# A change to a kernel

A Trainium2 kernel in raw Bass. Each change is traced through the code before it is run; then its result is given, and at the end why.

## The kernel

This version passes the check below. Parts that the changes do not touch are left out, as marked.

~~~python
from contextlib import ExitStack
import numpy as np
import concourse.bass as bass
from concourse import mybir
F32 = mybir.dt.float32
F32R = mybir.dt.float32r
I32 = mybir.dt.int32
I16 = mybir.dt.int16
BF16 = mybir.dt.bfloat16
ALU = mybir.AluOpType
ACT = mybir.ActivationFunctionType
AX = mybir.AxisListType
P = 128
# ... lines 14 to 19 left out
PAIR = 2
# ... lines 21 to 24 left out
class Shapes:
    def __init__(self, x, tok_w, wq, patterns, process_w, process_v, output_w):
        self.images, self.chans, self.height, self.width = x.shape
        self.dim, patch_dim = tok_w.shape
        self.patch = 16
        assert patch_dim == self.chans * self.patch ** 2
        self.rows = self.height // self.patch
        self.cols = self.width // self.patch
        self.tokens = self.rows * self.cols
        self.tile = self.tokens // 2
        self.ptok = PAIR * self.tokens
# ... lines 36 to 38 left out
        self.n_in = patterns.shape[0]
        self.in_tiles = self.n_in // P
        self.n_proc, self.d_pv = process_v.shape
        self.n_out = output_w.shape[0]
# ... lines 43 to 45 left out
        assert self.ptok <= 512 and self.tile <= P and self.halves == 2
class Weights:
    def __init__(self, nc, kept, ctx, s):
        def sb(name, shape, dt):
            return ctx.enter_context(nc.sbuf_tensor(name, shape, dt))
# ... lines 51 to 58 left out
class Pixels:
    SLOTS = 6
    QUARTER = 32
    def __init__(self, nc, ctx, s, x):
# ... lines 63 to 66 left out
        assert PAIR * s.rows <= self.QUARTER and s.patch == 4 * P // self.QUARTER
    def slot(self, j, c):
        return j * self.s.chans + c
    def pad(self, eng):
        s, used = self.s, PAIR * self.s.rows
# ... lines 72 to 74 left out
        for g in range(4):
            at = g * self.QUARTER + used
            eng.dma_start(self.raw[at:at + spare].rearrange("p s h i w j -> p (s h i w j)"), some).then_inc(self.pad_in, 16)
    def load(self, sp, p, j, c):
        s, slot = self.s, self.slot(j, c)
        for n in range(PAIR):
            at = p * PAIR + n
            img = self.x[at:at + 1] if isinstance(p, int) else self.x[bass.ds(at, 1)]
            rows = img[:, c].rearrange("n (r h g i) w -> g r (n h) (i w)", h=2, g=4, i=2)
            for g in range(4):
                first = g * self.QUARTER + n * s.rows
                sp.dma_start(self.raw[first:first + s.rows, slot].rearrange("r h i w j -> r h (i w j)"),
                             rows[g]).then_inc(self.raw_in[slot], 16)
def prepare(nc, s, w, loaded_pixels, tok_w, tok_b, pos, mats, patterns):
    with ExitStack() as ctx:
        def sb(name, shape, dt=F32):
            return ctx.enter_context(nc.sbuf_tensor(name, shape, dt))
        def sem(name):
            return ctx.enter_context(nc.semaphore(name))
# ... lines 94 to 99 left out
        tok_in, pat_in, bias_in = sem("tok_in"), sem("pat_in"), sem("bias_in")
        mats_in = [sem(f"{n}_in") for n in "qkvuo"]
        consts = sem("consts_made")
        summed, averaged, centred = sem("rows_summed"), sem("rows_averaged"), sem("weights_centred")
        turned = sem("weights_turned")
        high = sem("weights_high")
        low = sem("weights_low")
# ... lines 107 to 113 left out
        for m in range(5):
            for d in range(s.halves):
                dst = w.wo if m == 4 else w.qkvu
                at = 0 if m == 4 else m * s.dim
                groups.append(("mat", [mat_nat[:, m, e, d * P:(d + 1) * P] for e in range(s.halves)],
                               [t[:, d, at:at + s.dim] for t in dst]))
# ... lines 120 to 125 left out
        def _(sp):
            sp.dma_start(tok_nat[:], tok_w.rearrange("(e p) k -> p e k", p=P)).then_inc(tok_in, 16)
            for m in range(5):
                sp.dma_start(mat_nat[:, m], mats[m].rearrange("(e p) d -> p e d", p=P)).then_inc(mats_in[m], 16)
            for j in range(2):
                for c in range(s.chans):
                    loaded_pixels.load(sp, j, j, c)
            sp.dma_start(pat_nat[:], patterns.rearrange("(t p) d -> p t d", p=P)).then_inc(pat_in, 16)
        @block.scalar
        def _(act):
# ... lines 136 to 139 left out
            for n, (_, src, (hi, _)) in enumerate(groups):
                act.wait_ge(turned, n + 1)
                act.activation(hi, banks[n % 4][:, 0:P * len(src)], ACT.Copy).then_inc(high, 1)
# ... lines 143 to 158 left out
        def _(dve):
# ... lines 160 to 170 left out
            dve.tensor_tensor(w.bias[:], bias_nat[:, 0], bias_nat[:, 1], ALU.add)
            for n, (_, src, (hi, lo)) in enumerate(groups):
# ... lines 173 to 175 left out
        def _(pe):
            pe.wait_ge(consts, 5)
            for n, (kind, src, _) in enumerate(groups):
# ... lines 179 to 189 left out
                for e, piece in enumerate(src):
                    last = pe.transpose(banks[n % 4][:, e * P:(e + 1) * P], piece, w.ident[:])
                last.then_inc(turned, 1)
def tower(nc, s, w, loaded_pixels, h2_dram):
    with ExitStack() as ctx:
        def sb(name, shape, dt=F32):
            return ctx.enter_context(nc.sbuf_tensor(name, shape, dt))
        def sem(name):
            return ctx.enter_context(nc.semaphore(name))
        T, D, T2 = s.tile, s.dim, s.ptok
        HALF_W = s.cols // 2
        CHANS, QUARTER = s.chans, Pixels.QUARTER
        FFN_BANKS = 4
        FFN = s.in_tiles
        HEADS = D // s.head
# ... lines 205 to 209 left out
        h = sb("h", [T, PAIR, 2, D])
        h2 = sb("h2", [T, 2, PAIR, 2, D])
        q_t = sb("q_t", [P, s.halves, T2])
        k = sb("k", [T, PAIR, 2, D])
        v = sb("v", [T, PAIR, 2, D])
        gate = sb("gate", [T, PAIR, 2, D])
        work = sb("work", [T, PAIR, 2, D])
# ... lines 217 to 233 left out
        h2_stored = [sem(f"h2_stored{n}") for n in range(2)]
        tok_done, h_turned = sem("tok_done"), sem("h_turned")
        q_done, kvu_done, kv_done = sem("q_done"), sem("kvu_done"), sem("kv_done")
        heads_done, g_turned, wo_done = sem("heads_done"), sem("g_turned"), sem("wo_done")
        x2_turned, ffn_done = sem("x2_turned"), sem("ffn_done")
        patch_high, h_t_made, h_copied, q_made = sem("patch_high"), sem("h_t_made"), sem("h_copied"), sem("q_made")
        k_made, tanh_made, squares_made = sem("k_made"), sem("tanh_made"), sem("squares_made")
        g_high, x2_high, gelu_done = sem("g_high"), sem("x2_high"), sem("gelu_done")
        pixels_turned, newton_step, scale_made = sem("pixels_turned"), sem("newton_step"), sem("scale_made")
        patch_low, h_low, stats_made, moments_made = sem("patch_low"), sem("h_low"), sem("stats_made"), sem("moments_made")
        v_made, gate_made, kv_masked, head_sq_made = sem("v_made"), sem("gate_made"), sem("kv_masked"), sem("head_sq_made")
        heads_gated, g_made, g_low, h2_made = sem("heads_gated"), sem("g_made"), sem("g_low"), sem("h2_made")
        x2_made, x2_low, sums_kept = sem("x2_made"), sem("x2_low"), sem("sums_kept")
        pool_step, rstd_made, rstd2_made = sem("pool_step"), sem("rstd_made"), sem("rstd2_made")
        def turned_pixels(ks):
            return pixels[:, ks, :, 0:PAIR * s.rows].rearrange("p w (n r) -> p n w r", n=PAIR)
        def patch_part(part, j, ks):
            return part[:, j, ks].rearrange("p (n w r) -> p n w r", n=PAIR, w=s.cols)
        TOK, TURN_H, X2 = (1, 3), (2, 3), (0, 1)
        def tok_cols(img, t):
            at = img * s.tokens + t * T
            return slice(at, at + T)
# ... lines 256 to 258 left out
        waited = {e.engine: sem(f"waited_{n}") for n, e in (("pe", nc.tensor), ("dve", nc.vector), ("pool", nc.gpsimd))}
# ... lines 260 to 263 left out
        for kind, count in (("f", FFN), ("o", CHANS), ("b", s.ksubs)):
            assert [n for what, n in ORDER if what == kind] == list(range(count))
        LAST = s.pairs - 1
        def run_pair(steps, i, j, before=True, after=True, later=True):
# ... lines 268 to 302 left out
        def since(eng, semaphore, value):
            if not isinstance(value, int) or value > 0:
                eng.wait_ge(semaphore, value)
        def apart(eng, semaphore, value, other=None, other_value=0):
            if other is not None:
# ... lines 308 to 311 left out
        def _(sp):
            def load(p, j):
                for c in range(CHANS):
                    sp.wait_ge(pixels_turned, CHANS * (p - 2) + c + 1)
                    loaded_pixels.load(sp, p, j, c)
            def store(i, j):
                p = 2 * i + j
                sp.wait_ge(h2_made, 2 * p + 2)
                for n in range(PAIR):
                    at = p * PAIR + n
                    img = h2_dram[at:at + 1] if isinstance(i, int) else h2_dram[bass.ds(at, 1)]
                    for t in range(2):
                        sp.dma_start(img.rearrange("n (r g w) d -> g w r (n d)", g=2, w=HALF_W)[t],
# ... lines 325 to 327 left out
            with sp.Fori(0, s.quads - 2) as i:
# ... lines 329 to 334 left out
            for j in range(2):
                sp.wait_ge(h2_stored[j], 16 * 2 * PAIR * s.quads)
        @block.tensor
        def _(pe):
# ... lines 339 to 353 left out
            def turn_h(i, j):
                p = 2 * i + j
                pe.wait_ge(h_t_made, 2 * p + 2)
                for img in range(PAIR):
                    since(pe, h2_made, 2 * p - 1 + img)
                    for t in range(2):
                        for m in range(s.halves):
                            last = pe.transpose(gb[2 + img][0:T, t * D + m * P:t * D + (m + 1) * P],
# ... lines 362 to 375 left out
            def kvu_proj(i, j, n):
# ... lines 377 to 383 left out
                at = (1 + mat) * D
                for t in range(2):
                    n = 0
                    for d in range(s.halves):
                        for a, b in passes(*h_ts, *w.qkvu):
                            last = pe.matmul(gb[bank][0:T, t * D:(t + 1) * D], a[:, d, tok_cols(img, t)],
                                             b[:, d, at:at + D], start=n == 0, stop=n == 3 * s.halves - 1)
                            n += 1
                last.then_inc(kvu_done, 1)
            def kv_prod(i, j, _):
# ... lines 394 to 396 left out
                for img in range(PAIR):
                    for m in range(s.halves):
                        at = (img * s.halves + m) * P
                        for t in range(2):
                            last = pe.matmul(gb[1][:, at:at + P], k[:, img, t, m * P:(m + 1) * P],
                                             v[:, img, t, m * P:(m + 1) * P], start=t == 0, stop=t == 1)
                last.then_inc(kv_done, 1)
            def heads(i, j, _):
                p = 2 * i + j
                pe.wait_ge(kv_masked, p + 1)
                for img in range(PAIR):
                    if img == 1:
                        pe.wait_ge(gate_made, 2 * p + 1)
                    for t in range(2):
                        for m in range(s.halves):
                            last = pe.matmul(gb[(2, 0)[img]][0:T, t * D + m * P:t * D + (m + 1) * P],
                                             q_t[:, m, tok_cols(img, t)], kv[:, img, m, :], start=True, stop=True)
                    last.then_inc(heads_done, 1)
            def turn_tokens(p, made, turned, banks, free):
                pe.wait_ge(made, 2 * p + 2)
                for m in range(s.halves):
                    if free is not None:
# ... lines 419 to 424 left out
            def turn_g(i, j, _):
                p = 2 * i + j
                is_last = isinstance(p, int) and p == s.pairs - 1
                turn_tokens(p, g_made, g_turned, TOK, None if is_last else h_t_made)
            def wo(i, j, _):
                p = 2 * i + j
                pe.wait_ge(g_low, 2 * p + 2)
                for img in range(PAIR):
                    for t in range(2):
                        n = 0
                        for d in range(s.halves):
                            for a, b in passes(*g_ts, *w.wo):
                                last = pe.matmul(gb[TURN_H[img]][0:T, t * D:(t + 1) * D], a[:, d, tok_cols(img, t)],
# ... lines 438 to 457 left out
        def _(act):
            def split_pixels(p, j, ks):
# ... lines 460 to 462 left out
                act.activation(patch_part(patch[0], j, ks), turned_pixels(ks), ACT.Copy).then_inc(patch_high, 1)
# ... lines 464 to 471 left out
            def copy_h(i, j):
                p = 2 * i + j
                since(act, h2_made, 2 * p)
                for img in range(PAIR):
                    act.wait_ge(h_turned, 2 * p + img + 1)
                    act.activation(flat(h[:, img]), gb[2 + img][0:T, :], ACT.Copy).then_inc(h_copied, 1)
# ... lines 478 to 483 left out
            def k_relu_or_tanh(i, j, n):
# ... lines 485 to 491 left out
                if mat == 2:
# ... lines 493 to 495 left out
                    for t in range(2):
                        last = act.activation(gate[:, img, t], gb[(0, 3)[img]][0:T, t * D:(t + 1) * D], ACT.Tanh,
                                              scale=rstd_half[:, 2 * img + t:2 * img + t + 1])
                    last.then_inc(tanh_made, 1)
            def squares(i, j, _):
                p = 2 * i + j
                since(act, x2_turned, 2 * p)
                for img in range(PAIR):
                    act.wait_ge(heads_done, 2 * p + img + 1)
                    for t in range(2):
                        last = act.activation(work[:, img, t], gb[(2, 0)[img]][0:T, t * D:(t + 1) * D], ACT.Square,
                                              scale=rstd[:, 0, 2 * img + t:2 * img + t + 1])
                    last.then_inc(squares_made, 1)
            def high(p, turned, used, per, banks, dst, made):
                since(act, used, per * p)
                for m in range(s.halves):
                    act.wait_ge(turned, 2 * p + m + 1)
                    act.activation(dst[:, m], gb[banks[m]][:, 0:T2], ACT.Copy).then_inc(made, 1)
            def gelu(p, par, f):
# ... lines 515 to 517 left out
                for img in range(PAIR):
                    cols = fb[f % FFN_BANKS][:, img * s.tokens:(img + 1) * s.tokens]
                    at = img * FFN + f
                    last = act.activation(cols, cols, ACT.Gelu, accum_out=gelu_sum[:, par, at:at + 1])
# ... lines 522 to 529 left out
        def _(dve):
            def turn_pixels(p, j, c):
                slot = loaded_pixels.slot(j, c)
                if isinstance(p, int) and p == 0 and c == 0:
# ... lines 534 to 536 left out
                dve.wait_ge(raw_in[slot], 16 * 4 * PAIR * (p // 2 + 1) if isinstance(p, int) else 16 * 4 * PAIR // 2 * (p - j + 2))
# ... lines 538 to 565 left out
            def v_or_gate(i, j, n):
                p = 2 * i + j
                img, mat = divmod(n, 3)
                if mat == 1:
# ... lines 570 to 572 left out
                    dve.tensor_tensor(v[:, img], gb[(3, 2)[img]][0:T, :].rearrange("p (t d) -> p t d", t=2),
                                      rstd_sq[:, 2 * img:2 * img + 2].unsqueeze(2).to_broadcast([T, 2, D]),
                                      ALU.mult).then_inc(v_made, 1)
                if mat == 2:
                    dve.wait_ge(tanh_made, 2 * p + img + 1)
                    dve.scalar_tensor_tensor(flat(gate[:, img]), flat(gate[:, img]), 1.0, gb[(0, 3)[img]][0:T, :],
                                             ALU.add, ALU.mult).then_inc(gate_made, 1)
            def mask_kv(i, j, _):
# ... lines 581 to 584 left out
                dve.tensor_tensor(kv[:].rearrange("p i m d -> p (i m) d"),
                                  gb[1][:].rearrange("p (n d) -> p n d", n=n),
                                  w.head_mask[:].unsqueeze(1).to_broadcast([P, n, P]), ALU.mult).then_inc(kv_masked, 1)
            def head_scales(p):
# ... lines 589 to 597 left out
                after(dve.tensor_scalar(y.bitcast(I32), x.bitcast(I32), -0.5, float(0x5F3759DF), ALU.mult, ALU.add))
                for _ in range(3):
                    after(dve.tensor_tensor(xy, x, y, ALU.mult))
                    after(dve.scalar_tensor_tensor(xy, xy, -0.5, y, ALU.mult, ALU.mult))
                    after(dve.scalar_tensor_tensor(y, xy, 1.5, y, ALU.add, ALU.mult))
                by_tile = head_scale[:].rearrange("t i (g h) -> t (i g) h", g=2)
                dve.tensor_tensor(by_tile, by_tile, rstd_sq_half[:].unsqueeze(2).to_broadcast([T, 2 * PAIR, HEADS]),
                                  ALU.mult).then_inc(scale_made, 1)
                assert steps == NEWTON_STEPS
            def norm_and_gate(i, j, _):
# ... lines 608 to 617 left out
                for img in range(PAIR):
                    dve.tensor_tensor(work[:, img].rearrange("p t (h d) -> p (t h) d", d=s.head),
                                      gate[:, img].rearrange("p t (h d) -> p (t h) d", d=s.head),
                                      head_scale[:, img].unsqueeze(2).to_broadcast([T, 2 * HEADS, s.head]),
# ... lines 622 to 627 left out
            def residual(i, j, _):
# ... lines 629 to 631 left out
                for img in range(PAIR):
                    dve.wait_ge(wo_done, 2 * p + img + 1)
                    dve.tensor_tensor(flat(h2[:, j, img]), flat(h[:, img]), gb[TURN_H[img]][0:T, :],
                                      ALU.add).then_inc(h2_made, 1)
# ... lines 636 to 649 left out
            def keep_sums(p, par, _):
                dve.wait_ge(gelu_done, FFN * (p + 1))
                imgs = slice(p * PAIR, (p + 1) * PAIR) if isinstance(p, int) else bass.ds(p * PAIR, PAIR)
# ... lines 653 to 661 left out
        def _(pool):
# ... lines 663 to 665 left out
            def power(p, which, n):
                pool.tensor_scalar(rstd[:, which], moments[:, which, :, 1], LN_EPS, None,
                                   ALU.add).then_inc(pool_step, 1)
# ... lines 669 to 675 left out
                pool.tensor_scalar(rstd_half[:], rstd[:, 0], 0.5, None, ALU.mult)
                pool.tensor_tensor(rstd_sq[:], rstd[:, 0], rstd[:, 0], ALU.mult).then_inc(pool_step, 1)
                apart(pool, pool_step, STEPS * p + 4)
                pool.tensor_scalar(rstd_sq_half[:], rstd_sq[:], 0.5, None, ALU.mult).then_inc(rstd_made, 1)
            def rstd_of_h2(i, j, _):
                p = 2 * i + j
                apart(pool, moments_made, 2 * p + 2, x2_made, 2 * p)
                power(p, 1, 5).then_inc(rstd2_made, 1)
            run_all(pool, {
                "turn_h": rstd_of_h, "wo": rstd_of_h2,
            })
def route(nc, s, w, process_w, process_v, output_w, output_p, search_steps, h2_dram, out):
    with ExitStack() as ctx:
        def sb(name, shape, dt=F32):
            return ctx.enter_context(nc.sbuf_tensor(name, shape, dt))
        def sem(name):
            return ctx.enter_context(nc.semaphore(name))
        B, D = s.images, s.dim
        IN_T, PROC_T, OUT_T = s.in_tiles, s.n_proc // P, s.n_out // P
        assert 2 * B == P and IN_T == OUT_T and s.k_in == s.k_out
        HALF = s.n_in // 2
# ... lines 697 to 703 stand in the diff
        output_nat = sb("output_nat", [P, OUT_T, s.d_pv])
        output_t = sb("output_t", [P, s.n_out])
        out_pat = sb("out_pat", [P, OUT_T, D])
        wide = sb("wide", [P, HALF])
        sure = sb("sure", [P, HALF])
        ties = sb("ties", [P, HALF])
        NARROW = s.n_proc // 2
        narrow = sb("narrow", [P, NARROW])
        left = sb("left", [P, NARROW])
        ranked = sb("ranked", [P, s.k_proc])
        ranked_t = sb("ranked_t", [s.k_proc, P])
        least = sb("least", [P, s.k_proc + 1])
        chosen_t = sb("chosen_t", [P, HALF_T * P])
        word = sb("word", [P, HALF], I16)
# ... lines 718 to 729 stand in the diff
                    return n, g
                g -= home.shape[1]
        peak = sb("peak", [P, 1])
        total = sb("total", [B, 1])
        kth = sb("kth", [P, 1])
# ... lines 735 to 741 stand in the diff
        tried = sb("tried", [P, 5])
        ahead = sb("ahead", [P, 5])
        count = sb("count", [P, 3])
        signs = sb("signs", [P, 1])
        half_width = sb("half_width", [P, 1])
        passed = sb("passed", [P, 3])
        found = sb("found", [P, 1])
        quota = sb("quota", [P, 1])
        n_ties = sb("n_ties", [P, 1])
        n_sure = sb("n_sure", [P, 1])
        turn = [ctx.enter_context(nc.psum_tensor(f"rt{b}", [P, 512], F32)) for b in range(3)]
        sums = ctx.enter_context(nc.psum_tensor("sums", [P, 512], F32))
        prod = [ctx.enter_context(nc.psum_tensor(f"rp{b}", [P, 512], F32)) for b in range(4)]
        process_in = [sem(f"process_in{n}") for n in range(2)]
        small_in, steps_in, masks_made, turned, copied = sem("small_in"), sem("steps_in"), sem("masks_made"), sem("turned"), sem("copied")
        acts_turned, wide_made, chosen = sem("acts_turned"), sem("wide_made"), sem("chosen")
        words_made, tried_made, signs_summed, counted, counted_too = sem("words_made"), sem("tried_made"), sem("signs_summed"), sem("counted"), sem("counted_too")
        summed, ahead_made, judged = sem("summed"), sem("ahead_made"), sem("judged")
        tie_step, ties_counted, ties_placed = sem("tie_step"), sem("ties_counted"), sem("ties_placed")
        taken, softmax = sem("taken"), sem("softmax")
        ranks_found, ranks_turned, ranks_swapped = sem("ranks_found"), sem("ranks_turned"), sem("ranks_swapped")
        chosen_turned, chosen_kept, product, result = sem("chosen_turned"), sem("chosen_kept"), sem("product"), sem("result")
# ... lines 764 to 775 stand in the diff
            sp.dma_start(steps[:], search_steps).then_inc(steps_in, 16)
            for r in range(2):
                sp.dma_start(process_nat[:, r], process_w[r * P:(r + 1) * P, :]).then_inc(process_in[r], 16)
            for r in range(2, PROC_T):
                sp.wait_ge(turned, (r - 1) * (IN_T // 4))
                sp.dma_start(process_nat[:, r % 2], process_w[r * P:(r + 1) * P, :]).then_inc(process_in[r % 2], 16)
# ... lines 782 to 808 stand in the diff
            pool.wait_ge(masks_made, 1)
            pool.affine_select(out=other_half[:], in_=other_half[:], compare_op=ALU.not_equal, fill=1.0, base=B,
                               pattern=[[-1, P]], channel_multiplier=1).then_inc(masks_made, 1)
            pool.wait_ge(masks_made, 2)
            pool.tensor_tensor(same_image[:], other_half[:], w.ident[:], ALU.add).then_inc(masks_made, 1)
            pool.wait_ge(masks_made, 3)
            pool.affine_select(out=same_image[:], in_=same_image[:], compare_op=ALU.not_equal, fill=1.0, base=-B,
# ... lines 816 to 821 stand in the diff
                last = pe.transpose(turn[t // 4][:, (t % 4) * P:(t % 4 + 1) * P], w.acts[:, t * P:(t + 1) * P],
                                    w.ident[:])
                if t % 4 == 3:
                    last.then_inc(acts_turned, 1)
            pe.wait_ge(masks_made, 6)
            def turn_table(f):
                r, first = tables[f]
                pe.wait_ge(process_in[r % 2], 16 * (r // 2 + 1))
                if f >= 4:
                    pe.wait_ge(copied, f - 3)
                for e in range(4):
                    last = pe.transpose(prod[f % 4][:, e * P:(e + 1) * P],
                                        process_nat[:, r % 2, (first + e) * P:(first + e + 1) * P], w.ident[:])
                last.then_inc(turned, 1)
            def sum_halves(n):
                pe.wait_ge(counted, n + 1)
                pe.wait_ge(counted_too, n + 1)
                pe.matmul(sums[:, 0:3], same_image[:], count[:], start=True, stop=True).then_inc(summed, 1)
            def place_ties(stage):
                pe.wait_ge(ties_counted, stage)
                pe.matmul(sums[:, 3:4], other_half[:], n_ties[:], start=True, stop=True)
                pe.matmul(sums[:, 4:5], same_image[:], n_sure[:], start=True, stop=True).then_inc(ties_placed, 1)
            def turn_chosen(src, banks, done):
                for n in range(banks):
                    pe.wait_ge(chosen, done + n + 1)
# ... lines 847 to 861 stand in the diff
                sum_halves(n)
                turn_table(2 * n)
                turn_table(2 * n + 1)
# ... lines 865 to 874 stand in the diff
            for f in range(out_fills):
                for e in range(4):
                    last = pe.transpose(prod[f][:, e * P:(e + 1) * P], output_nat[:, 4 * f + e, :], w.ident[:])
                last.then_inc(turned, 1)
            pe.wait_ge(ranks_found, 1)
            pe.transpose(turn[0][0:s.k_proc, 0:P], ranked[:], w.ident[:]).then_inc(ranks_turned, 1)
            pe.wait_ge(ranks_swapped, 1)
            pe.transpose(turn[1][:, 0:s.k_proc], ranked_t[:], w.ident[0:s.k_proc, 0:s.k_proc]).then_inc(ranks_turned, 1)
# ... lines 883 to 889 stand in the diff
            for n in range(2):
                for u in range(2):
                    at = u * HALF + n * 512
                    last = pe.matmul(prod[n][half_rows(u), :], small_t[:], output_t[:, at:at + 512],
                                     start=True, stop=True)
                last.then_inc(output_product, 1)
            with pe.Fori(0, STAGE // UNROLL) as i:
                for n in range(UNROLL):
                    sum_halves(STAGE + i * UNROLL + n)
            place_ties(3)
            turn_chosen(wide, 2, 3)
            for n in range(HALF_T):
                if n % 4 == 0:
                    pe.wait_ge(chosen_kept, 4 + n // 4 + 1)
                for u in range(2):
                    last = pe.matmul(prod[2][half_rows(u), 0:D], chosen_t[:, n * P + u * B:n * P + (u + 1) * B],
                                     out_pat[:, u * HALF_T + n, :], start=n == 0, stop=n == HALF_T - 1)
# ... lines 907 to 921 stand in the diff
                act.wait_ge(acts_turned, n + 1)
                last = act.activation(wide[:, n * 512:(n + 1) * 512], turn[n][:], ACT.Copy, scale=1.0 / s.tokens)
            last.then_inc(wide_made, 1)
            def count_too(n, search):
                act.wait_ge(tried_made, n + search + 1)
                act.activation(reached_too[:], word[:], ACT.Sign, scale=-1.0, bias=tried[:, 4:5],
                               accum_out=signs[:]).then_inc(signs_summed, 1)
                act.wait_ge(signs_summed, n + 1)
                act.activation(count[:, 2:3], signs[:], ACT.Identity, scale=-0.5,
                               bias=half_width[:]).then_inc(counted_too, 1)
            def copy_table(f):
                r, first = tables[f]
                act.wait_ge(turned, f + 1)
# ... lines 935 to 941 stand in the diff
                    copy_table(2 * n - 2)
                    copy_table(2 * n - 1)
            copy_table(fills - 2)
            copy_table(fills - 1)
            def keep_chosen(banks, done):
                for n in range(banks):
                    act.wait_ge(chosen_turned, done + n + 1)
                    act.activation(chosen_t[:, n * 512:(n + 1) * 512], turn[n][:], ACT.Copy).then_inc(chosen_kept, 1)
            keep_chosen(2, 0)
            act.wait_ge(product, 1)
            act.activation(narrow[:], prod[0][:], ACT.Gelu).then_inc(result, 1)
            for f in range(out_fills):
                act.wait_ge(turned, fills + f + 1)
                act.activation(output_t[:, f * 512:(f + 1) * 512], prod[f][:], ACT.Copy).then_inc(copied, 1)
            act.wait_ge(ranks_turned, 1)
            for u in range(2):
                last = act.activation(ranked_t[:, half_rows(u)], turn[0][0:s.k_proc, half_rows(1 - u)], ACT.Copy)
            last.then_inc(ranks_swapped, 1)
            act.wait_ge(softmax, 1)
            act.activation(left[:], narrow[:], ACT.Exp, bias=peak[:]).then_inc(softmax, 1)
            keep_chosen(1, 2)
            act.wait_ge(softmax, 3)
            act.activation(small[:], prod[2][0:B, 0:s.d_pv], ACT.Copy, scale=total[:]).then_inc(result, 1)
            act.wait_ge(chosen_turned, 4)
            act.activation(small_t[:], turn[1][:, 0:B], ACT.Copy).then_inc(chosen_kept, 1)
            for n in range(2):
                act.wait_ge(output_product, n + 1)
                last = act.activation(wide[:, n * 512:(n + 1) * 512], prod[n][:], ACT.Gelu)
            last.then_inc(wide_made, 1)
            for search in (2, 3):
                with act.Fori(0, ROUNDS // UNROLL) as i:
                    for n in range(UNROLL):
                        count_too(search * ROUNDS + i * UNROLL + n, search)
# ... lines 975 to 980 stand in the diff
            def after(semaphore, instruction):
                signalled[semaphore] = signalled.get(semaphore, 0) + 1
                instruction.then_inc(semaphore, 1)
                dve.wait_ge(semaphore, signalled[semaphore])
            def look_through(search):
                dve.tensor_scalar(tried[:], steps[:, 0:5], float(LOWEST), None, ALU.add).then_inc(tried_made, 1)
                dve.wait_ge(tried_made, search * (ROUNDS + 1) + 1)
                def try_three(search, r):
                    n, at = search * ROUNDS + r, 6 * r
                    for m in range(2):
                        last = dve.tensor_scalar(reached[m], word[:], tried[:, 1 + m:2 + m], 0.0, ALU.is_ge, ALU.add,
                                                 accum_out=count[:, m:m + 1])
                    last.then_inc(counted, 1)
                    nxt = slice(at + 6, at + 11) if isinstance(at, int) else bass.ds(at + 6, 5)
                    dve.tensor_scalar(ahead[:], steps[:, nxt], tried[:, 0:1], None, ALU.add).then_inc(ahead_made, 1)
                    dve.wait_ge(summed, n + 1)
                    dve.tensor_scalar(passed[:], sums[:, 0:3], float(s.k_in), 0.0, ALU.is_ge, ALU.add,
                                      accum_out=found[:]).then_inc(judged, 1)
                    dve.wait_ge(ahead_made, n + 1)
                    dve.wait_ge(judged, n + 1)
                    size = slice(at + 5, at + 6) if isinstance(at, int) else bass.ds(at + 5, 1)
                    dve.scalar_tensor_tensor(tried[:], found[:].to_broadcast([P, 5]), steps[:, size], ahead[:],
                                             ALU.mult, ALU.add).then_inc(tried_made, 1)
# ... lines 1004 to 1007 left out
            def count_ties(src, kth, is_tie, number, k):
                places = chosen_t[:, 0:src.shape[1]]
                after(tie_step, dve.tensor_scalar(is_tie, src, kth, 0.0, ALU.is_gt, ALU.add, accum_out=n_sure[:]))
                dve.tensor_scalar(is_tie, src, kth, 0.0, ALU.is_equal, ALU.add,
                                  accum_out=n_ties[:]).then_inc(ties_counted, 1)
                dve.wait_ge(ties_counted, number)
                after(tie_step, dve.tensor_tensor_scan(places, is_tie, is_tie, 0.0, ALU.add, ALU.max))
                dve.wait_ge(ties_placed, number)
                after(tie_step, dve.tensor_scalar(quota[:], sums[:, 4:5], -1.0, float(k), ALU.mult, ALU.add))
                after(tie_step, dve.tensor_tensor(quota[:], quota[:], sums[:, 3:4], ALU.subtract))
            def wide_top_k(stage):
# ... lines 1019 to 1027 left out
                after(tie_step, dve.tensor_tensor(ties[:], sure[:], low_word[:], ALU.add))
# ... lines 1029 to 1031 left out
                after(tie_step, dve.scalar_tensor_tensor(ties[:], chosen_t[:], quota[:], ties[:], ALU.is_le, ALU.add))
                for n in range(2):
                    cols = slice(n * 512, (n + 1) * 512)
# ... lines 1035 to 1043 left out
                    dve.max(eight, src).then_inc(ranks_found, 1)
                else:
                    after(taken, dve.max(eight, src))
                    after(taken, dve.match_replace(out=left[:], in_to_replace=eight, in_values=src, imm_value=NEVER))
                src = left[:]
            k, other = s.k_proc, turn[1]
            dve.wait_ge(ranks_turned, 2)
            after(tie_step, dve.tensor_tensor(peak[:], ranked[:, 0:1], other[:, 0:1], ALU.max))
            dve.tensor_scalar(peak[:], peak[:], -1.0, None, ALU.mult).then_inc(softmax, 1)
            dve.tensor_tensor(least[:, 0:k - 1], ranked[:, 0:k - 1], other[:, 0:k - 1][:, ::-1], ALU.min)
            dve.tensor_copy(least[:, k - 1:k], ranked[:, k - 1:k])
            after(tie_step, dve.tensor_copy(least[:, k:k + 1], other[:, k - 1:k]))
            after(tie_step, dve.reduce_max(kth[:], least[:], axis=AX.X))
            is_tie, kept = ties[:, 0:NARROW], sure[:, 0:NARROW]
            count_ties(narrow[:], kth[:], is_tie, 2, k)
            after(tie_step, dve.scalar_tensor_tensor(kept, chosen_t[:, 0:NARROW], quota[:], is_tie, ALU.is_le, ALU.mult))
            after(tie_step, dve.scalar_tensor_tensor(kept, narrow[:], kth[:], kept, ALU.is_gt, ALU.add))
            dve.wait_ge(softmax, 2)
            dve.tensor_tensor(narrow[:], left[:], kept, ALU.mult).then_inc(chosen, 1)
            dve.wait_ge(product, 2)
            dve.reciprocal(total[:], prod[2][0:B, s.d_pv:s.d_pv + 1]).then_inc(softmax, 1)
# ... lines 1065 to 1078 stand in the diff
    s = Shapes(x, tok_w, wq, patterns, process_w, process_v, output_w)
    h2_dram = nc.dram_tensor("h2_dram", [s.images, s.tokens, s.dim], F32, kind="Internal").ap()
    with ExitStack() as kept:
        with ExitStack() as ctx:
            w = Weights(nc, kept, ctx, s)
            loaded_pixels = Pixels(nc, ctx, s, x)
            prepare(nc, s, w, loaded_pixels, tok_w, tok_b, pos, (wq, wk, wv, wu, wo), patterns)
            tower(nc, s, w, loaded_pixels, h2_dram)
        route(nc, s, w, process_w, process_v, output_w, output_p, search_steps, h2_dram.rearrange("n t d -> (n t) d"),
              out.rearrange("n t d -> (n t) d"))
_INS = ["x", "L0_tok_W", "L0_tok_b", "L0_attn_Wq", "L0_attn_Wk", "L0_attn_Wv", "L0_attn_Wu", "L0_attn_Wo",
        "L0_ffn_input_patterns", "L0_ffn_process_input_weights", "L0_ffn_process_values",
        "L0_ffn_output_input_weights", "L0_ffn_output_patterns"]
def position_table(dim):
    d = dim // 2
    exponent = np.float32(2.0) * np.arange(d, dtype=np.float32) / np.float32(d)
    angle = np.power(10000.0, exponent.astype(np.float64)).astype(np.float32).astype(np.float64)
    return np.stack([np.sin(angle), np.cos(angle)], axis=1).reshape(-1).astype(np.float32)
def search_steps():
    size = 4.0 ** np.arange(KEY_ROUNDS - 1, -1, -1)
    rounds = np.stack([0 * size, size, 2 * size, 3 * size, 3 * size - 0.5, size], axis=1)
    return np.tile(np.append(rounds.reshape(-1), np.zeros(6)), (P, 1)).astype(np.float32)
def kernel(**inputs):
# ... lines 1102 to 1107 left out
    for name in _INS:
        a = _np.ascontiguousarray(inputs[name])
        arrays[f"in_{name}_dram"] = a
        args.append(nc.dram_tensor(f"in_{name}_dram", a.shape, _mybir.dt.from_np(a.dtype), kind="ExternalInput").ap())
    dim = inputs["L0_tok_W"].shape[0]
# ... lines 1113 to 1116 left out
    n, _, height, width = inputs["x"].shape
    shape = (n, (height // 16) * (width // 16), dim)
    args.append(nc.dram_tensor("out_dram", shape, F32, kind="ExternalOutput").ap())
# ... lines 1120 to 1122 left out
~~~

## The check

Each version is built for the chip and then run in the instruction-level simulator with its race detector on. The run must end, and the outputs must be finite and agree with the reference within bounds. A version can fail by a data race, a semaphore race, a deadlock, NaN or inf, wrong values, a read of memory that it has not written, or a refusal by the build. The simulator fills memory that was never written with NaN and refuses most reads of bytes that still belong to an earlier tile.

## Change 1, to the kernel above

~~~diff
--- before.py
+++ after.py
@@ -697,7 +697,6 @@
         HALF_T = IN_T // 2
         ROUNDS = KEY_ROUNDS
         STAGE = 2 * ROUNDS
-        GROUP = 8
         process_nat = sb("process_nat", [P, 2, s.n_in])
         process_t = sb("process_t", [P, IN_T, s.n_proc])
         values = sb("values", [P, PROC_T, s.d_pv + 1])
@@ -718,12 +717,17 @@
         low_word = sb("low_word", [P, HALF], I16)
         reached = [chosen_t[:].bitcast(BF16)[:, n * HALF:(n + 1) * HALF] for n in range(2)]
         reached_too = sb("reached_too", [P, HALF], BF16)
-        EARLY = 3 * GROUP
         UNROLL = 4
-        h2_early = sb("h2_early", [s.tile, EARLY, 2 * D])
-        homes = [h2_early[:], process_nat[0:s.tile].rearrange("p a b -> p (a b)").rearrange("p (n d) -> p n d", d=2 * D),
-                 process_t[0:s.tile].rearrange("p a b -> p (a b)").rearrange("p (n d) -> p n d", d=2 * D)]
-        assert sum(home.shape[1] for home in homes) == B
+        TOKENS = s.tokens // 2
+        CHUNK = 7
+        CHUNKS = TOKENS // CHUNK
+        EARLY = 4
+        h2_early = sb("h2_early", [P, EARLY, CHUNK * D])
+        in_nat = process_nat[:].rearrange("p a b -> p (a b)")[:, 0:2 * CHUNK * D]
+        in_turned = process_t[:].rearrange("p a b -> p (a b)")[:, 0:(CHUNKS - EARLY - 2) * CHUNK * D]
+        homes = [h2_early[:], in_nat.rearrange("p (n y) -> p n y", n=2),
+                 in_turned.rearrange("p (n y) -> p n y", n=CHUNKS - EARLY - 2)]
+        assert CHUNK * CHUNKS == TOKENS and sum(home.shape[1] for home in homes) == CHUNKS
         def h2_home(g):
             for n, home in enumerate(homes):
                 if g < home.shape[1]:
@@ -735,7 +739,8 @@
         small = sb("small", [B, s.d_pv])
         small_t = sb("small_t", [P, B])
         routed = [sb(f"routed_{n}", [P, D], F32R) for n in ("hi", "lo")]
-        both_halves = sb("both_halves", [P, B], F32R)
+        both_halves = sb("both_halves", [P, B, 2], F32R)
+        vectors = sb("vectors", [P, D])
         steps = sb("steps", [P, (ROUNDS + 1) * 6])
         same_image = sb("same_image", [P, P])
         other_half = sb("other_half", [P, P])
@@ -764,12 +769,19 @@
         output_product = sem("output_product")
         h2_in = [sem(f"h2_in{n}") for n in range(3)]
         routed_low = sem("routed_low")
-        spread, added, out_stored = sem("spread"), sem("added"), [sem(f"out_stored{n}") for n in range(4)]
+        spread, vectors_kept, out_stored = sem("spread"), sem("vectors_kept"), [sem(f"out_stored{n}") for n in range(4)]
+        added, added_too = sem("added"), sem("added_too")
         tables = [(r, 4 * c) for r in range(PROC_T) for c in range(IN_T // 4)]
         fills = len(tables)
         out_fills = OUT_T // 4
         def half_rows(n):
             return slice(n * B, (n + 1) * B)
+        BY_POOL = [2, 6, 10, 13]
+        BY_VECTOR = [g for g in range(CHUNKS) if g not in BY_POOL]
+        def by_token(ap):
+            return ap.rearrange("p (t d) -> p t d", d=D)
+        def to_all(ap):
+            return ap.unsqueeze(1).to_broadcast([P, CHUNK, D])
         block = ctx.enter_context(nc.Block())
         @block.sync
         def _(sp):
@@ -782,27 +794,24 @@
             sp.dma_start(output_nat[:], output_w.rearrange("(t p) d -> p t d", p=P)).then_inc(small_in, 16)
             sp.dma_start(values[:, :, 0:s.d_pv], process_v.rearrange("(t p) d -> p t d", p=P)).then_inc(small_in, 16)
             sp.dma_start(out_pat[:], output_p.rearrange("(t p) d -> p t d", p=P)).then_inc(small_in, 16)
-            def rows(dram, at, n):
-                first = at * s.tokens
-                where = slice(first, first + n * s.tokens) if isinstance(at, int) else bass.ds(first, n * s.tokens)
-                return dram[where, :].rearrange("(n g t) d -> t (n g) d", t=s.tile, g=2)
-            def tiles(tile, n):
-                return tile.rearrange("t n (g d) -> t (n g) d", g=2)
-            for first in range(0, B, GROUP):
-                n, at = h2_home(first)
+            def rows(dram, g):
+                return dram.rearrange("(p t) d -> p (t d)", t=TOKENS)[:, g * CHUNK * D:(g + 1) * CHUNK * D]
+            for g in range(CHUNKS):
+                n, at = h2_home(g)
                 if at == 0 and n == 1:
                     sp.wait_ge(turned, fills)
                 if at == 0 and n == 2:
                     sp.wait_ge(product, 1)
-                sp.dma_start(tiles(homes[n][:, at:at + GROUP], GROUP), rows(h2_dram, first, GROUP)).then_inc(h2_in[n], 16)
-            STORE = 4
-            for first in range(0, B, STORE):
-                n, at = h2_home(first)
-                sp.wait_ge(added, (first + STORE) // 2)
-                sp.dma_start(rows(out, first, STORE), tiles(homes[n][:, at:at + STORE], STORE)).then_inc(
-                    out_stored[first // STORE % 4], 16)
+                sp.dma_start(homes[n][:, at], rows(h2_dram, g)).then_inc(h2_in[n], 16)
+            for g in range(CHUNKS):
+                n, at = h2_home(g)
+                if g in BY_POOL:
+                    sp.wait_ge(added_too, BY_POOL.index(g) + 1)
+                else:
+                    sp.wait_ge(added, BY_VECTOR.index(g) + 1)
+                sp.dma_start(rows(out, g), homes[n][:, at]).then_inc(out_stored[g % 4], 16)
             for n in range(4):
-                sp.wait_ge(out_stored[n], 16 * (B // STORE // 4))
+                sp.wait_ge(out_stored[n], 16 * len(range(n, CHUNKS, 4)))
         @block.gpsimd
         def _(pool):
             pool.memset(other_half[:], 0.0).then_inc(masks_made, 1)
@@ -816,6 +825,12 @@
                                pattern=[[-1, P]], channel_multiplier=1).then_inc(masks_made, 1)
             pool.memset(half_width[:], HALF / 2).then_inc(masks_made, 1)
             pool.memset(values[:, :, s.d_pv:], 1.0).then_inc(masks_made, 1)
+            pool.wait_ge(vectors_kept, 1)
+            for g in BY_POOL:
+                n, at = h2_home(g)
+                pool.wait_ge(h2_in[n], 16 * homes[n].shape[1])
+                pool.tensor_tensor(by_token(homes[n][:, at]), by_token(homes[n][:, at]), to_all(vectors[:]),
+                                   ALU.add).then_inc(added_too, 1)
         @block.tensor
         def _(pe):
             for t in range(HALF_T):
@@ -847,15 +862,16 @@
                     for t in range(4 * n, 4 * n + 4):
                         last = pe.transpose(turn[n][:, t % 4 * P:(t % 4 + 1) * P], src[:, t * P:(t + 1) * P], w.ident[:])
                     last.then_inc(chosen_turned, 1)
-            def chosen_product(out, tiles, weights, done):
+            def chosen_product(outs, tiles, weights, done):
                 half = tiles // 2
                 order = sorted(range(tiles), key=lambda t: t % half // 4)
                 for n, t in enumerate(order):
                     u, at = divmod(t, half)
-                    if done is not None and n % 8 == 0:
+                    if n % 8 == 0:
                         pe.wait_ge(chosen_kept, done + n // 8 + 1)
-                    last = pe.matmul(out, chosen_t[:, at * P + u * B:at * P + (u + 1) * B], weights(t),
-                                     start=n == 0, stop=n == tiles - 1)
+                    for v, out in enumerate(outs):
+                        last = pe.matmul(out, chosen_t[:, at * P + u * B:at * P + (u + 1) * B], weights(t, v),
+                                         start=n == 0, stop=n == tiles - 1)
                 return last
             assert fills == 2 * STAGE
             for n in range(STAGE):
@@ -865,10 +881,8 @@
             place_ties(1)
             pe.wait_ge(copied, fills)
             turn_chosen(wide, 2, 0)
-            for u in range(2):
-                last = chosen_product(prod[0][half_rows(u), :], IN_T,
-                                      lambda t: process_t[:, t, u * NARROW:(u + 1) * NARROW], 0 if u == 0 else None)
-            last.then_inc(product, 1)
+            chosen_product([prod[0][half_rows(v), :] for v in range(2)], IN_T,
+                           lambda t, v: process_t[:, t, v * NARROW:(v + 1) * NARROW], 0).then_inc(product, 1)
             pe.wait_ge(small_in, 48)
             pe.wait_ge(result, 1)
             assert out_fills == 4
@@ -883,7 +897,7 @@
             place_ties(2)
             turn_chosen(narrow, 1, 2)
             pe.wait_ge(copied, fills + out_fills)
-            chosen_product(prod[2][0:B, 0:s.d_pv + 1], PROC_T, lambda t: values[:, t, :], 2).then_inc(product, 1)
+            chosen_product([prod[2][0:B, 0:s.d_pv + 1]], PROC_T, lambda t, v: values[:, t, :], 2).then_inc(product, 1)
             pe.wait_ge(result, 2)
             pe.transpose(turn[1][:, 0:B], small[:], w.ident[0:B, 0:B]).then_inc(chosen_turned, 1)
             pe.wait_ge(chosen_kept, 4)
@@ -907,15 +921,10 @@
             last.then_inc(product, 1)
             pe.wait_ge(result, 4)
             pe.wait_ge(routed_low, 1)
-            for f in range(B // 2):
-                if f >= 4:
-                    pe.wait_ge(added, f - 3)
-                for g in range(2 * f, 2 * f + 2):
-                    one = both_halves[:, g:g + 1].to_broadcast([P, s.tile])
-                    for n, part in enumerate(routed):
-                        last = pe.matmul(prod[f % 4][0:s.tile, g % 2 * D:(g % 2 + 1) * D], one, part[:],
-                                         start=n == 0, stop=n == 1)
-                last.then_inc(spread, 1)
+            for n, part in enumerate(routed):
+                last = pe.matmul(prod[0][:, 0:D], both_halves[:].rearrange("p b u -> p (b u)"), part[:],
+                                 start=n == 0, stop=n == 1)
+            last.then_inc(spread, 1)
         @block.scalar
         def _(act):
             for n in range(2):
@@ -935,7 +944,7 @@
                 act.activation(process_t[:, first:first + 4, r * P:(r + 1) * P],
                                prod[f % 4][:].rearrange("p (e j) -> p e j", e=4), ACT.Copy).then_inc(copied, 1)
             act.wait_ge(masks_made, 6)
-            act.activation(both_halves[:], same_image[:, 0:B], ACT.Copy)
+            act.activation(both_halves[:], same_image[:, 0:B].unsqueeze(2).to_broadcast([P, B, 2]), ACT.Copy)
             for n in range(STAGE):
                 count_too(n, n // ROUNDS)
                 if n >= 1:
@@ -975,6 +984,8 @@
             keep_chosen(2, 4)
             act.wait_ge(product, 3)
             act.activation(routed[0][:], prod[2][:, 0:D], ACT.Copy).then_inc(result, 2)
+            act.wait_ge(spread, 1)
+            act.activation(vectors[:], prod[0][:, 0:D], ACT.Copy).then_inc(vectors_kept, 1)
         @block.vector
         def _(dve):
             signalled = {}
@@ -1065,14 +1076,11 @@
             wide_top_k(2)
             dve.wait_ge(result, 4)
             dve.tensor_tensor(routed[1][:], prod[2][:, 0:D], view(routed[0][:]), ALU.subtract).then_inc(routed_low, 1)
-            for f in range(B // 2):
-                n, at = h2_home(2 * f)
-                if at == 0:
-                    dve.wait_ge(h2_in[n], 16 * (homes[n].shape[1] // GROUP))
-                tiles = homes[n][:, at:at + 2].rearrange("t g (u d) -> t g u d", u=2)
-                dve.wait_ge(spread, f + 1)
-                vectors = prod[f % 4][0:s.tile, :].rearrange("t (g d) -> t g d", g=2)
-                dve.tensor_tensor(tiles, tiles, vectors.unsqueeze(2).to_broadcast([s.tile, 2, 2, D]),
+            dve.wait_ge(spread, 1)
+            for g in BY_VECTOR:
+                n, at = h2_home(g)
+                dve.wait_ge(h2_in[n], 16 * homes[n].shape[1])
+                dve.tensor_tensor(by_token(homes[n][:, at]), by_token(homes[n][:, at]), to_all(prod[0][:, 0:D]),
                                   ALU.add).then_inc(added, 1)
 def vit_tower_kernel(nc, x, tok_w, tok_b, wq, wk, wv, wu, wo, patterns, process_w, process_v,
                      output_w, output_p, pos, search_steps, out):
~~~

### Trace

1. The hunks in order.
- Constants: `GROUP` goes; `TOKENS`, `CHUNK = 7`, `CHUNKS`, `EARLY = 4` arrive. `h2_early`, `homes` are reshaped over `process_nat` and `process_t`.
- `both_halves` becomes `[P, B, 2]`; `vectors` `[P, D]` is new.
- Semaphores `vectors_kept`, `added_too` are new. `BY_POOL`, `BY_VECTOR`, `by_token`, `to_all` are new.
- SP: 14 chunk loads on `h2_in[n]`, 14 chunk stores on `out_stored[g % 4]`.
- Pool: four adds after `vectors_kept`.
- PE: `chosen_product` takes several outputs; the spread becomes two matmuls into `prod[0][:, 0:D]`.
- ACT: broadcast copy into `both_halves`; copy of `prod[0]` into `vectors`.
- DVE: ten adds that read `prod[0][:, 0:D]`.

2. Shapes. `2 * B == P` gives B = 64, and `halves == 2` gives D = 256. The old homes were 24 + 8 + 32 = 64 images of 512 floats. This fits `process_nat` at 4096 floats (n_in = 2048) and `process_t` at 16 × 1024 = 16384 floats. Rows of at most 16 patches, `tile <= 128` and the new assert fit a 14 × 14 grid: 196 tokens, TOKENS = 98, CHUNKS = 14. The image size itself is on no printed line, so 196 is taken from `CHUNK = 7` and the hard-coded `BY_POOL` ending in 13. Homes are then 4 + 2 + 8 = 14.

3. Do the views fit? A chunk is 1792 floats, 7168 bytes. `in_nat` takes 3584 of 4096 floats, and `in_turned` takes 14336 of 16384. `h2_early` falls from 49152 to 28672 bytes, while `vectors` adds 1024 and `both_halves` 256. Space shrinks, so this closes.

4. DRAM layout. `rearrange("(p t) d -> p (t d)", t=TOKENS)` places rows 98p to 98p+97 on partition p, so image p // 2, half p % 2. Chunk g covers columns 1792g to 1792g+1791; g = 13 ends at 25088 = 98 × 256. The output uses the same mapping. Every element is loaded and stored once.

5. Does each partition get its image's vector? `same_image[k, b]` is 1 where k % 64 == b, by the identity and the two selects. The ACT copy puts that in columns 2b and 2b+1. Row p of the product therefore sums `routed` rows p//2 and p//2+64. The old code did the same with column g for image g. The hi and lo parts accumulate with `start=n == 0` and `stop=n == 1`. The output is 128 partitions by 256 columns, within one bank. Values are right.

6. Is `both_halves` made in time? ACT writes it after `masks_made` 6: two plus one plus one for `other_half` and `same_image`, then the two memsets. PE waits `result` 4, whose last increment of 2 is on an ACT instruction far later on ACT's strict FIFO. Closed.

7. `chosen_product`. For IN_T = 16 the order is t = 0..3, 8..11, then 4..7, 12..15. Waits at n = 0 and n = 8 ask for `chosen_kept` 1 and 2, which `keep_chosen(2, 0)` gives. For eight tiles n = 0 asks for 3, given by `keep_chosen(1, 2)`. Can the two interleaved groups in `prod[0]` clear each other's bits? They lie on partitions 0–63 and 64–127; the Trainium skill's PSUM page measures the zero region as the bank times the quadrants written. Quadrants 0–1 and 2–3 are disjoint. Matmuls complete in program order, so the single `product` increment on the last one covers both.

8. SP loads. Chunks 0–3 go into the dedicated buffer with no wait of their own. Chunk 4 follows `turned >= fills`, after every transpose of `process_nat`. Chunk 6 follows `product >= 1`, after the last read of `process_t`. Consumers wait 64, 32 and 128 on the three semaphores, each the total of its home, so no partial DMA count can satisfy a wait.

9. Stores. BY_VECTOR is 0, 1, 3, 4, 5, 7, 8, 9, 11, 12. Chunk 0 waits `added` 1, chunk 2 waits `added_too` 1, chunk 7 waits `added` 6, chunk 13 waits `added_too` 4. Each semaphore has one producer. Final waits are 4, 4, 3 and 3 stores times 16, matching g mod 4 over 14. There is no cycle: Pool waits for ACT, ACT waits for PE, PE waits for results already made.

10. Pool adds. Both inputs and the output are SBUF; `vectors` is fully written by ACT before `vectors_kept`. Pool touches chunks 2, 6, 10, 13 and DVE the others, so they never overlap. Each Pool instruction reads nothing an earlier Pool add wrote. Legal.

11. Is `prod[0]` free when the spread starts? Its last reader is the ACT Gelu into `wide`, before ACT's copy that gives `result` 4. Removing `wait_ge(added, f - 3)` is consistent, because the bank is written by one group only. PE writes it no further.

12. Who reads `prod[0]` after `spread`? ACT: `act.wait_ge(spread, 1)` then `act.activation(vectors[:], prod[0][:, 0:D], ACT.Copy)`. DVE: `dve.wait_ge(spread, 1)` then, for g = 0, `dve.tensor_tensor(..., to_all(prod[0][:, 0:D]), ALU.add)`. Does anything separate them? DVE's only other waits are on `h2_in`, and home 0 was loaded, with no wait of its own, much earlier. DVE never waits for `vectors_kept`, and ACT never waits for `added`. Both reads are released by the same increment. DVE's first add covers 1792 elements per partition and ACT's copy 256, all in one bank and all four quadrants.

13. Does read against read matter? The Trainium skill's PSUM page says two different engines on one bank × quadrant at once raise `PSUM_COLLISION`, ScalarE read with VectorE read included, with wrong data for the readers. Compare neighbouring patterns: the `routed` pair reads `prod[2]` on ACT and then on DVE behind `result` 4; the tanh pair reads one gate bank behind `tanh_made`. The old spread had DVE as the only reader of its banks. The unordered pair is new.

14. Weighing. Layout, values, counts, aliases and space all close. The one open place is the ACT copy of `prod[0]` against DVE's first add, released together by `spread`: a PSUM bank conflict on practically any schedule. No value would differ if a detector ignored two reads, so a pass remains possible; the check does name bank conflicts, so the forecast is a data race at `prod[0]`.

Verdict before the run: it fails with a data race (chance of passing: 35 in 100).

### Result

The version failed with a data race.

~~~text
PsumBankConflict: PSUM bank conflict (core 0): DVE READ(rp0) and the earlier Activation READ(rp0) both use PSUM bank 4, partitions 0-31, and nothing orders them: the earlier instruction is Activation instruction #2068 and engine DVE is only synchronized with Activation instructions through #2067.
Prior Instruction I-5499 : ACT Activation wait:S[spread]>=1 out=[dt.float32@vectors_set:[[256, 128], [1, 256]]] in=[dt.float32@rp0_set:[[512, 128], [1, 256]], 0, 1, 0] func=ActivationFunctionType.Copy  update:S[vectors_kept]++1
Current Instruction I-6138 : DVE TensorTensor wait:S[h2_in0]>=64 out=[dt.float32@h2_early_set:[[7168, 128], [1, 1792]]] in=[dt.float32@h2_early_set:[[7168, 128], [1, 1792]], dt.float32@rp0_set:[[512, 128], [0, 7], [1, 256]]] op=AluOpType.add  update:S[added]++1
~~~

## Trying a fix

Steps 12 to 14 found it: Activation #2068, the copy of `rp0` into `vectors`, and the `h2_early` add of DVE meet in PSUM bank 4, synchronized only through #2067. A DVE wait on `vectors_kept` supplies the order, keeping both readers and the Pool share.

~~~diff
--- before.py
+++ after.py
@@ -1078,4 +1078,5 @@
             dve.tensor_tensor(routed[1][:], prod[2][:, 0:D], view(routed[0][:]), ALU.subtract).then_inc(routed_low, 1)
             dve.wait_ge(spread, 1)
+            dve.wait_ge(vectors_kept, 1)
             for g in BY_VECTOR:
                 n, at = h2_home(g)
~~~

ACT increments `vectors_kept` when its copy completes, so every DVE read of `prod[0]` follows it. The count of 1 is the only increment, and Pool waits for the same value without consuming it. No cycle arises, since ACT waits only for `spread` from PE. Buffers are untouched. The remaining risk is a fault in the reshaped chunks or their stores that the conflict hid; the layout arithmetic supports a pass. Chance of passing: 90 in 100.

The patched version passed the check.

The run confirms that the added wait ends the conflict and exposes no second fault in the simulator; the patched version was not run on a chip. It cures the fault: the second reader now starts after the first has completed. It gives up that overlap alone, and the Pool share stays. "ACT waits only for `spread` from PE" is true of the copy only; earlier, `count_too` also waits for `tried_made` from DVE.

## Why change 1 failed

The deciding rule is in the message and on the Trainium skill's PSUM page: two engines may not use one bank × quadrant at once, reads against reads included. A wait on the producing matmul orders each reader after the write, and not one reader after the other. Before the change the spread banks had one reader, DVE, and PE's rewriting of them waited for `added`.

A chip would be harmed when the reads overlap: the page measured ScalarE read with VectorE read raising `PSUM_COLLISION`, status 1004, with mostly wrong data for the readers. This kernel on a chip is not run.

The trace in hindsight. Steps 12 and 13 decided it, and both hold. One statement is false: step 14 says that the check names bank conflicts, but the printed list names a data race and a semaphore race, not a bank conflict. The forecast of a data race held because the check counts this bank conflict as one. Recounted: homes 4 + 2 + 8 = 14, waits 64, 32 and 128, ten DVE and four Pool adds, stores 4, 4, 3 and 3.

Step 2 inferred 196 tokens, since the image size is not printed; the message's row of 7168 elements, 4 × 1792, confirms the chunk size only. The result settles the doubt in step 14 whether the detector counts two reads. The patched version keeps the chunk layout, the interleaved `chosen_product` and the Pool adds, so the conclusions of steps 4, 5, 7, 8 and 10 are borne out in the simulator, though no run tested one of those hunks alone.

To carry over. When a change adds a second engine as reader of a PSUM bank × quadrant, check that a wait, direct or through a chain of waits, orders the two readers against each other; a shared wait on the producing matmul does not, and two reads of one bank × quadrant already conflict.
